# A change to a kernel

A Trainium2 kernel in raw Bass. Each change is traced through the code before it is run; then its result is given, and at the end why.

## The inputs

From the reference program:

~~~python
kernel_name = 'mk_prb_d1_jaxref_r8_6e9a6e'
~~~

The reference program's inputs, by name, type and shape:

~~~text
L0_attn_x: float32 [16, 256, 256]
L0_attn_wq: float32 [256, 256]
L0_attn_wk: float32 [256, 256]
L0_attn_wv: float32 [256, 256]
L0_attn_wo: float32 [256, 256]
L0_attn_fq1_w: float32 [16, 16]
L0_attn_fq1_b: float32 [16]
L0_attn_fq2_w: float32 [16, 16]
L0_attn_fq2_b: float32 [16]
L0_attn_fk1_w: float32 [16, 16]
L0_attn_fk1_b: float32 [16]
L0_attn_fk2_w: float32 [16, 16]
L0_attn_fk2_b: float32 [16]
L0_attn_norm_w: float32 [16]
L0_ffn_router_w: float32 [8, 256]
L0_ffn_gate_w: float32 [8, 512, 256]
L0_ffn_up_w: float32 [8, 512, 256]
L0_ffn_down_w: float32 [8, 256, 512]
~~~

## The kernel

This version passes the check below. Parts that the changes do not touch are left out, as marked.

~~~python
from contextlib import ExitStack
import concourse.bass as bass
from concourse import mybir
from concourse.alu_op_type import AluOpType as ALU
F32 = mybir.dt.float32
F32R = mybir.dt.float32r
BF16 = mybir.dt.bfloat16
I32 = mybir.dt.int32
U32 = mybir.dt.uint32
ACT = mybir.ActivationFunctionType
X_AXIS = mybir.AxisListType.X
P = 128
NT = 4096
D = 256
KC = D // P
BLK = 512
NBLK = NT // BLK
TT = BLK // P
DK = 16
HH = P // DK
PAIRS = HH // 2
NE = 8
# ... lines 23 to 27 left out
AUG = D + NE
FT = 256
SUB = FT // P
MAX_TILES = NT // FT
WE = KC * NI * 2 + IC * D
# ... lines 33 to 38 stand in the diff
        self.eng, self.sem, self.base, self.n = eng, sem, base, 0
    def link(self, ins):
# ... lines 41 to 47 stand in the diff
            return ctx.enter_context(nc.sbuf_tensor(name, shape, dt))
        def ps(name, shape, dt=F32):
            return ctx.enter_context(nc.psum_tensor(name, shape, dt))
# ... lines 51 to 56 left out
        ident = sb("ident", [P, P])
        head_mask = sb("head_mask", [P, HH, DK])
        head_mean = sb("head_mean", [P, P])
        causal = sb("causal", [P, P])
        before = sb("before", [P, P], BF16)
        ones_bf = sb("ones_bf", [P, P], BF16)
# ... lines 63 to 65 left out
        lower_e = sb("lower_e", [P, NE, NE])
        parity = sb("parity", [P, 2])
        parity_b = sb("parity_b", [P, 2])
        eps = sb("eps", [P, 1])
        bq2 = sb("bq2", [P, 1])
# ... lines 71 to 81 stand in the diff
        w_lo = [sb(f"w_lo{i}", [P, WE], F32R) for i in range(2)]
        base = sb("base", [P, TT + 1, NE])
        from_end = sb("from_end", [P, TT])
        tile_no = sb("tile_no", [P, TT])
        idx_acc = sb("idx_acc", [P, NE, 2, NT // P])
# ... lines 87 to 89 left out
        def sb1(name, shape, dt=F32):
            return ph1.enter_context(nc.sbuf_tensor(name, shape, dt))
# ... lines 92 to 98 left out
        ln_o = sb1("ln_o", [P, 2, BLK])
        slot_i = sb1("slot_i", [P, TT, NE], I32)
        lo_i = sb1("lo_i", [P, TT, NE], I32)
        xna = sb1("xna", [P, TT, AUG])
        xT_hi = sb1("xT_hi", [P, KC, BLK], F32R)
        xT_lo = sb1("xT_lo", [P, KC, BLK], F32R)
        t2q = sb1("t2q", [P, 2, BLK])
        t2k = sb1("t2k", [P, 2, 2, BLK])
        q = sb1("q", [P, 2, BLK])
        kz = sb1("kz", [P, 2, 2, BLK])
        kf = sb1("kf", [P, 2, 2, P])
# ... lines 110 to 116 stand in the diff
        on_hi = sb1("on_hi", [P, 2, BLK], F32R)
        on_lo = sb1("on_lo", [P, 2, BLK], F32R)
        xr = sb1("xr", [P, TT, D])
        yout = sb1("yout", [P, TT, D])
        lg = sb1("lg", [P, TT, NE])
# ... lines 122 to 130 left out
        sel = sb1("sel", [P, TT, NE], BF16)
# ... lines 132 to 135 left out
        oh_hi = sb1("oh_hi", [P, TT * NE, NT // P])
        oh_rhs = sb1("oh_rhs", [P, TT * NE, 2, NT // P], BF16)
# ... lines 138 to 146 left out
        gT_hi = sb2("gT_hi", [P, KC, FT], F32R)
        gT_lo = sb2("gT_lo", [P, KC, FT], F32R)
        sg = sb2("sg", [P, IC, FT])
        h = sb2("h", [P, IC, FT])
        h_hi = sb2("h_hi", [P, IC, FT], F32R)
# ... lines 152 to 162 stand in the diff
                 "gi_step gathered xg_free ghi_ok glo_ok gu_ps silu_ok h_free hhi_ok hlo_ok y_ps ya_ok yd_ok "
# ... lines 164 to 177 stand in the diff
        block = ctx.enter_context(nc.Block())
        @block.sync
# ... lines 180 to 188 stand in the diff
                if not last:
                    sp.wait_ge(xn_ok, s + 1)
                    sp.dma_start(xa[:, :, :], x_blk[s + 1]).then_inc(x_in, DMA)
                sp.wait_ge(o_free, 2 * s + 2)
                sp.dma_start(xr[:, :, :], x_blk[s]).then_inc(xr_in, DMA)
                sp.wait_ge(w_ok, s + 1)
                sp.dma_start(table_blk[s], xna[:, :, :]).then_inc(table_in, DMA)
                sp.wait_ge(y_ok, 2 * s + 2)
                sp.dma_start(out_blk[s], yout[:, :, :]).then_inc(yout_free, DMA)
# ... lines 198 to 200 left out
            for e in range(1, NE):
                sp.wait_ge(wsplit, PIECES * e)
                sp.dma_start(w_raw[:, :], wffn[e]).then_inc(w_in, DMA)
        @block.gpsimd
        def _(pool):
            g = nc.gpsimd
            g.memset(ident[:, :], 0.0).then_inc(pool_step, 1)
            g.memset(head_mask[:, :, :], 1.0).then_inc(pool_step, 1)
            g.memset(causal[:, :], 1.0).then_inc(pool_step, 1)
            g.memset(before[:, :], 1.0).then_inc(pool_step, 1)
            g.memset(lower_e[:, :, :], 1.0).then_inc(pool_step, 1)
            pool.wait_ge(pool_step, 5)
# ... lines 213 to 216 left out
            g.affine_select(out=causal[:, :], in_=causal[:, :], compare_op=ALU.is_ge, fill=0.0,
                            base=0, pattern=[[1, P]], channel_multiplier=-1).then_inc(pool_step, 1)
            g.affine_select(out=before[:, :], in_=before[:, :], compare_op=ALU.is_ge, fill=0.0,
                            base=-1, pattern=[[1, P]], channel_multiplier=-1).then_inc(pool_step, 1)
            g.affine_select(out=lower_e[:, :, :], in_=lower_e[:, :, :], compare_op=ALU.is_ge, fill=0.0,
                            base=-1, pattern=[[1, NE], [-1, NE]], channel_multiplier=0).then_inc(pool_step, 1)
            pool.wait_ge(pool_step, 10)
            g.affine_select(out=head_mask[:, :, :], in_=head_mask[:, :, :], compare_op=ALU.is_ge, fill=0.0,
                            base=DK - 1, pattern=[[DK, HH], [0, DK]], channel_multiplier=-1).then_inc(pool_step, 1)
            pool.wait_ge(pool_step, 11)
# ... lines 227 to 238 left out
            g.memset(vz[:, :, :, :, :], 0.0)
            g.memset(yout[:, :, :], 0.0).then_inc(yout_free, DMA)
            g.tensor_scalar(head_mean[:, :], head_mask[:, :, :].rearrange("p h d -> p (h d)"), 1.0 / DK, None,
# ... lines 242 to 261 stand in the diff
                for half in range(2):
# ... lines 263 to 272 stand in the diff
                wlo = w_lo[par][:, bass.ds(c0, PW)]
                link(g.tensor_copy(whi, raw))
                g.tensor_tensor(wlo, raw, whi.bitcast(F32), ALU.subtract).then_inc(wsplit, 1)
            step = pool.alloc_register("pool_steps")
            pool.reg_mov(step, b_reg)
            def link(ins):
                ins.then_inc(pool_step, 1)
                pool.wait_ge(pool_step, pool.snap(step) + 1)
                pool.reg_add(step, step, 1)
                pool.sem_inc(pool_gate, 1)
            pool.wait_ge(w_in, DMA)
# ... lines 284 to 286 left out
            pool.wait_ge(table_in, DMA * NBLK)
            pool.wait_ge(yout_free, DMA * (NBLK + 1))
# ... lines 289 to 322 left out
            with pool.Fori(0, NE // 2) as ep:
                for par in range(2):
# ... lines 325 to 343 left out
                    for piece in range(1, PIECES):
                        with pool.If(n + PIECES - pool.snap(pieces) < piece + 1):
                            pool.wait_ge(w_free, ep * 2 + (par + 1))
                            pool.wait_ge(w_in, (ep * 2 + (par + 2)) * DMA)
# ... lines 348 to 354 left out
            pool.wait_ge(scattered, (pool.snap(done) + 1) * (SUB * DMA))
        @block.scalar
        def _(act):
            a = nc.scalar
            for f in range(4):
                act.wait_ge(fused_ps, f + 1)
                a.activation(wqk_hi[:, f, :, :].rearrange("p c n -> p (c n)"), A[f][:, :], ACT.Copy).then_inc(setup_act, 1)
            def token_rstd(s):
                act.wait_ge(var_ok, s + 1)
                a.activation(ln_x[:, :], var_eps[:, :], ACT.Ln).then_inc(ln_x_ok, 1)
                act.wait_ge(ln_x_ok, s + 1)
# ... lines 366 to 411 stand in the diff
            done = act.alloc_register("act_tiles")
            act.reg_mov(done, 0)
            def tokens_hi(n):
                act.wait_ge(xg_free, n + 2)
                a.activation(gT_hi[:, :, :].rearrange("p c t -> p (c t)"), A[0][:, :], ACT.Copy).then_inc(ghi_ok, 1)
            tokens_hi(0)
            with act.Fori(0, NE // 2) as ep:
                for par in range(2):
                    n = act.value_load(n_tiles[0:1, bass.ds(ep * 2 + par, 1)], min_val=1, max_val=MAX_TILES)
                    with act.Fori(0, n):
                        t = act.snap(done, min_val=0, max_val=NE * MAX_TILES - 1)
                        for ic in range(IC):
# ... lines 424 to 426 left out
                            a.activation(h_hi[:, ic, :], h[:, ic, :], ACT.Copy).then_inc(hhi_ok, 1)
                        tokens_hi(t + 1)
                        act.wait_ge(y_ps, t * SUB + 1)
                        act.wait_ge(scattered, (t + 3) * (SUB * DMA))
                        a.activation(ybuf[:, 0, :], O[0][:, 0:D], ACT.Copy,
                                     scale=w_tok[:, bass.ds(t * (SUB * NE) + (ep * 2 + par), 1)]).then_inc(ya_ok, 1)
                        act.reg_add(done, done, 1)
        @block.vector
        def _(dve):
            v = nc.vector
            c0 = Chain(dve, setup_dve)
            dve.wait_ge(loads, 3 * DMA)
            dve.wait_ge(masks, 1)
            for f in range(4):
                v.tensor_tensor(feat[:, f, :].rearrange("p (h d) -> p h d", h=HH), head_mask[:, :, :],
                                smalls[:, f * DK:(f + 1) * DK].unsqueeze(1).to_broadcast([P, HH, DK]),
                                ALU.mult).then_inc(feat_ok, 1)
            for par in range(2):
                last = v.tensor_reduce(parity[:, par:par + 1], head_mask[:, par:HH:2, 0:1].rearrange("p h d -> p d h"),
                                       axis=X_AXIS, op=ALU.add)
            c0.link(last)
# ... lines 448 to 460 stand in the diff
                                       wqk_hi[:, f, :, :].rearrange("p c n -> p (c n)").bitcast(F32), ALU.subtract)
                last.then_inc(fused_ok, 1)
            v.memset(mx[:, :], 0.0).then_inc(o_free, 2)
            chain_reg = dve.alloc_register("dve_base")
            dve.reg_mov(chain_reg, 0)
            def norm_stats(s, chain):
                dve.wait_ge(x_in, DMA * s + DMA)
                for t in range(TT):
                    last = v.bn_stats(stats[:, t, :], xa[:, t, :])
                chain.link(last)
                dve.sem_inc(dve_gate, 1)
                for t in range(TT):
                    last = v.bn_aggr(mv[:, t, :], stats[:, t, :])
                chain.link(last)
                v.tensor_scalar(var_eps[:, :], mv[:, :, 1], LN_EPS, None, ALU.add).then_inc(var_ok, 1)
# ... lines 476 to 481 left out
            def norm_apply(s, first=False):
                if not first:
                    dve.wait_ge(table_in, DMA * s)
                    dve.wait_ge(xt_ps, KC * s)
                for t in range(TT):
                    last = v.tensor_scalar(xna[:, t, 0:D], xa[:, t, :], mv[:, t, 0:1], rstd_x[:, t:t + 1],
                                           ALU.subtract, ALU.mult)
                last.then_inc(xn_ok, 1)
# ... lines 490 to 499 stand in the diff
                v.tensor_tensor(ls[:, :, :], lg[:, :, :], mx[:, :].unsqueeze(2).to_broadcast([P, TT, NE]),
                                ALU.subtract).then_inc(ls_ok, 1)
            def softmax_tail(s, chain):
                dve.wait_ge(ex_ok, s + 1)
                chain.link(v.tensor_reduce(sm[:, :], ex[:, :, :], axis=X_AXIS, op=ALU.add))
# ... lines 505 to 516 left out
            def choose(s, chain):
                chain.link(v.tensor_reduce(cum[:, :, :], c_gt[:, :, :, :], axis=X_AXIS, op=ALU.add))
                chain.link(v.tensor_scalar(keep[:, :, :], cum[:, :, :], TOP_P, None, ALU.is_le))
                v.tensor_copy(sel[:, :, :], keep[:, :, :]).then_inc(sel_ok, 1)
                v.tensor_tensor(xna[:, :, D:AUG], pr[:, :, :], keep[:, :, :], ALU.mult).then_inc(w_ok, 1)
            def slots(s, chain):
# ... lines 523 to 526 left out
                v.tensor_tensor(slot[:, :, :], A[2][:, 0:TT * NE].rearrange("p (t e) -> p t e", t=TT),
                                base[:, 0:TT, :], ALU.add).then_inc(rank_ok, 1)
# ... lines 529 to 539 left out
                v.tensor_tensor(oh_hi[:, :, :], hi_iota[:, :].unsqueeze(1).to_broadcast([P, n, NT // P]),
                                hi.unsqueeze(2).to_broadcast([P, n, NT // P]), ALU.is_equal).then_inc(slot_ok, 1)
                v.tensor_scalar(from_end[:, :], from_end[:, :], float(-BLK), None, ALU.add)
                chain.link(v.tensor_copy(base[:, 0, :], base[:, TT, :]))
            def one_hot(s, t):
                ins = v.tensor_tensor(oh_lo[:, t * NE:(t + 1) * NE, :], lo_iota[:, :].unsqueeze(1).to_broadcast([P, NE, P]),
                                      slot_lo[:, t, :].unsqueeze(2).to_broadcast([P, NE, P]), ALU.is_equal)
                if t == TT - 1:
                    ins.then_inc(lo_ok, 1)
            def head_norm(s, half, chain):
                dve.wait_ge(ro_ok, 2 * s + half + 1)
# ... lines 551 to 593 stand in the diff
                v.tensor_tensor(idx_acc[:, :, :, :].rearrange("p e a n -> p (e a n)"),
                                A[3][:, :], idx_acc[:, :, :, :].rearrange("p e a n -> p (e a n)"),
# ... lines 596 to 609 stand in the diff
            chain = Chain(dve, dve_step, None)
            norm_stats(0, chain)
# ... lines 612 to 618 stand in the diff
            block_step(NBLK - 1, True)
            chain = Chain(dve, dve_step, dve.snap(chain_reg))
            dve.wait_ge(idx_ok, NBLK)
            dve.wait_ge(table_in, DMA * NBLK)
            dve.wait_ge(yout_free, DMA * (NBLK + 1))
# ... lines 624 to 637 left out
            def tokens_lo(n):
                dve.wait_ge(ghi_ok, n + 1)
                v.tensor_tensor(gT_lo[:, :, :].rearrange("p c t -> p (c t)"), A[0][:, :],
                                gT_hi[:, :, :].rearrange("p c t -> p (c t)").bitcast(F32), ALU.subtract).then_inc(glo_ok, 1)
# ... lines 642 to 644 left out
            with dve.Fori(0, NE // 2) as ep:
                for par in range(2):
                    n = dve.value_load(n_tiles[0:1, bass.ds(ep * 2 + par, 1)], min_val=1, max_val=MAX_TILES)
                    with dve.Fori(0, n):
                        t = dve.snap(done, min_val=0, max_val=NE * MAX_TILES - 1)
                        for ic in range(IC):
# ... lines 651 to 653 left out
                            v.tensor_tensor(h_lo[:, ic, :], h[:, ic, :], h_hi[:, ic, :].bitcast(F32),
                                            ALU.subtract).then_inc(hlo_ok, 1)
                        tokens_lo(t + 1)
                        dve.wait_ge(y_ps, t * SUB + 2)
                        dve.wait_ge(scattered, (t + 3) * (SUB * DMA))
                        v.tensor_scalar(ybuf[:, 1, :], O[1][:, 0:D],
                                        w_tok[:, bass.ds(t * (SUB * NE) + (NE + par) + ep * 2, 1)], None,
                                        ALU.mult).then_inc(yd_ok, 1)
                        dve.reg_add(done, done, 1)
        @block.tensor
        def _(pe):
            mm = nc.tensor.matmul
            def product(out_ap, l_hi, l_lo, r_hi, r_lo, n, k):
                mm(out_ap, l_hi, r_hi, start=(k == 0), stop=False)
                mm(out_ap, l_hi, r_lo, start=False, stop=False)
                return mm(out_ap, l_lo, r_hi, start=False, stop=(k == n - 1))
            pe.wait_ge(natural, DMA)
            for f in range(4):
                pe.wait_ge(feat_ok, f + 1)
                for kc in range(KC):
                    for hc in range(2):
                        last = mm(A[f][:, kc * D + hc * P:kc * D + hc * P + P], nat[:, f // 2, hc, kc * P:(kc + 1) * P],
                                  feat[:, f, :], start=True, stop=True)
                last.then_inc(fused_ps, 1)
# ... lines 678 to 706 stand in the diff
                    pe.wait_ge(qk_ok, 6 * s + 3 * half + 3)
                rows = slice(32 * g, 32 * g + 32)
                for t in range(2):
# ... lines 710 to 722 stand in the diff
                    tok = slice((2 * b + 1) * P, (2 * b + 2) * P)
                    mm(O[half][:, tok], kv[:, half, b, :], q[:, half, tok], start=True, stop=True, skip_group_check=True)
                pe.wait_ge(s_ok, NGROUP * s + i + 1)
                for t in range(2):
# ... lines 727 to 790 stand in the diff
                    for t in range(TT):
                        n = t * NE + e
# ... lines 793 to 811 stand in the diff
            pe.nop().then_inc(xg_free, 1)
            pe.nop().then_inc(w_free, 1)
            pe.wait_ge(tab_ok, 1)
            pe.wait_ge(o_free, 2 * NBLK + 2)
            done = pe.alloc_register("pe_tiles")
            pe.reg_mov(done, 0)
            def tokens(n):
                pe.wait_ge(gathered, n * (SUB * DMA) + SUB * DMA)
# ... lines 820 to 826 left out
            with pe.Fori(0, NE // 2) as ep:
                for par in range(2):
# ... lines 829 to 831 left out
                    with pe.Fori(0, n):
# ... lines 833 to 845 left out
                        for ic in range(IC):
                            pe.wait_ge(hlo_ok, t * IC + (ic + 1))
                            w = slice(down0 + ic * D, down0 + (ic + 1) * D)
                            for sub in range(SUB):
                                tok = slice(sub * P, (sub + 1) * P)
# ... lines 851 to 855 left out
                    pe.wait_ge(y_ps, pe.snap(done) * SUB)
                    pe.nop().then_inc(w_free, 1)
def kernel(**inputs):
# ... lines 859 to 862 left out
    by_row = lambda w: w.reshape(KC, P, -1).transpose(1, 0, 2)
    heads = lambda v: np.tile(v, (HH, 1))
    arrays = {
        "x": a["x"].reshape(NT, D),
# ... lines 867 to 874 stand in the diff
    }
    arrays = {n: np.ascontiguousarray(v) for n, v in arrays.items()}
    nc = bacc.Bacc("TRN2", target_bir_lowering=False, num_devices=1)
# ... lines 878 to 880 left out
    build(nc, out=out, **args)
    r = run_bass_kernel_spmd(nc, [arrays], core_ids=[0])
    return r.results[0]["out"].reshape(inputs["L0_attn_x"].shape)
~~~

## The check

Each version is built for the chip and then run in the instruction-level simulator with its race detector on. The run must end, and the outputs must be finite and agree with the reference within bounds. A version can fail by a data race, a semaphore race, a deadlock, NaN or inf, wrong values, a read of memory that it has not written, or a refusal by the build. The simulator fills memory that was never written with NaN and refuses most reads of bytes that still belong to an earlier tile. The race detector takes semaphore waits and drains, with what follows from them, as order. Queue order serves between TensorE's matmuls and transposes, except in the row-tile case below; on another engine it does not order a compute instruction's write after an earlier compute instruction's read, whatever the distance. It also counts as data races, when nothing orders them, two engines on one PSUM bank and 32-partition quadrant, reads included; two matmuls from different row tiles of one tiling mode into one bank and quadrant; and two Pool instructions in which different Q7 cores both read or both write the same 16 partitions, the cores being counted from each operand's start partition. A wait on an engine's compute instruction covers its earlier compute instructions. Most reads of SBUF or PSUM bytes last written under another tensor's name are refused, padding included.

## Change 1, to the kernel above

~~~diff
--- before.py
+++ after.py
@@ -33,6 +33,7 @@
 PIECES = 4
 PW = WE // PIECES
 NGROUP = 2 * 2 * PAIRS
+NS = 4
 DMA = 16
 class Chain:
     def __init__(self, eng, sem, base=None):
@@ -41,7 +42,7 @@
         ins.then_inc(self.sem, 1)
         self.n += 1
         self.eng.wait_ge(self.sem, self.n if self.base is None else self.base + self.n)
-def build(nc, x, wqk_nat, small, wvo, router, wffn, out):
+def build(nc, x, wqk_nat, small, wvr, wo, wffn, out):
     ctx = ExitStack()
     with ctx:
         def sb(name, shape, dt=F32):
@@ -71,11 +72,10 @@
         smalls = sb("smalls", [P, 4 * DK + 5])
         wqk_hi = sb("wqk_hi", [P, 4, KC, D], F32R)
         wqk_lo = sb("wqk_lo", [P, 4, KC, D], F32R)
-        wvo_hi = sb("wvo_hi", [P, 2, KC, D], F32R)
-        wvo_lo = sb("wvo_lo", [P, 2, KC, D], F32R)
-        rt_raw = sb("rt_raw", [P, KC, NE])
-        rt_hi = sb("rt_hi", [P, KC, NE], F32R)
-        rt_lo = sb("rt_lo", [P, KC, NE], F32R)
+        wvr_hi = sb("wvr_hi", [P, KC, AUG], F32R)
+        wvr_lo = sb("wvr_lo", [P, KC, AUG], F32R)
+        wo_hi = sb("wo_hi", [P, KC, D], F32R)
+        wo_lo = sb("wo_lo", [P, KC, D], F32R)
         feat = sb("feat", [P, 4, P])
         w_raw = sb("w_raw", [P, WE])
         w_hi = [sb(f"w_hi{i}", [P, WE], F32R) for i in range(2)]
@@ -110,7 +110,7 @@
         k_tok = sb1("k_tok", [P, 2, 2, P])
         kv = sb1("kv", [P, 2, 2, P])
         vz = sb1("vz", [P, TT, 2 * PAIRS, 4, DK])
-        s_sb = sb1("s_sb", [P, 2, 4, P])
+        s_sb = sb1("s_sb", [P, NS, 4, P])
         sq = sb1("sq", [P, 2, BLK])
         rstd_o = sb1("rstd_o", [P, 2, BLK])
         on = sb1("on", [P, 2, BLK])
@@ -152,11 +152,14 @@
         h_lo = sb2("h_lo", [P, IC, FT], F32R)
         ybuf = sb2("ybuf", [P, SUB, D])
         w_tok = sb2("w_tok", [P, (NE * MAX_TILES + 1) * SUB * NE])
-        A = [ps(f"A{i}", [P, 512]) for i in range(4)]
+        A_all = ps("A_all", [P, 4, 512])
+        A = [A_all[:, i, :] for i in range(4)]
         S = [ps(f"S{i}", [P, 512]) for i in range(2)]
+        scores_banks = S + A[0:2]
+        values_banks = [A[2], A[3], A[0], A[1]]
         O = [ps(f"O{i}", [P, 512]) for i in range(2)]
         names = ("loads natural masks feat_ok fused_ps fused_ok split_ok setup_dve setup_act "
-                 "x_in xn_ok xt_ps xhi_ok xlo_ok lg_ps lg_ok proj_ps t2_ok qk_ok v_ok kf_ok kt_ps kt_ok kv_ps kv_ok "
+                 "x_in xn_ok xt_ps xhi_ok xlo_ok lg_ok proj_ps t2_ok qk_ok v_ps v_ok kf_ok kt_ps kt_ok kv_ps kv_ok "
                  "s_ps s_ok pv_ps sq_ok ms_ps ro_ok var_ok rs0_ok ln_x_ok ln_o_ok on_ok onhi_ok onlo_ok wo_ps o_free xr_in yout_free y_ok "
                  "ls_ok ex_ok sel_ok rank_ps rank_ok slot_ok lo_ok oh_ok idx_ps idx_ok w_ok table_in "
                  "dve_step pool_step act_step tab_ok w_in wsplit w_free "
@@ -164,14 +167,15 @@
                  "wt_ok scattered pool_gate dve_gate pe_gate")
         sems = {n: sem(n) for n in names.split()}
         (loads, natural, masks, feat_ok, fused_ps, fused_ok, split_ok, setup_dve, setup_act,
-         x_in, xn_ok, xt_ps, xhi_ok, xlo_ok, lg_ps, lg_ok, proj_ps, t2_ok, qk_ok, v_ok, kf_ok, kt_ps, kt_ok, kv_ps, kv_ok,
+         x_in, xn_ok, xt_ps, xhi_ok, xlo_ok, lg_ok, proj_ps, t2_ok, qk_ok, v_ps, v_ok, kf_ok, kt_ps, kt_ok, kv_ps, kv_ok,
          s_ps, s_ok, pv_ps, sq_ok, ms_ps, ro_ok, var_ok, rs0_ok, ln_x_ok, ln_o_ok, on_ok, onhi_ok, onlo_ok, wo_ps, o_free, xr_in, yout_free, y_ok,
          ls_ok, ex_ok, sel_ok, rank_ps, rank_ok, slot_ok, lo_ok, oh_ok, idx_ps, idx_ok, w_ok, table_in,
          dve_step, pool_step, act_step, tab_ok, w_in, wsplit, w_free,
          gi_step, gathered, xg_free, ghi_ok, glo_ok, gu_ps, silu_ok, h_free, hhi_ok, hlo_ok, y_ps, ya_ok, yd_ok,
          wt_ok, scattered, pool_gate, dve_gate, pe_gate) = [sems[n] for n in names.split()]
         nat = w_raw[:, 0:2 * KC * D].rearrange("p (m c k) -> p m c k", m=2, c=KC)
-        vo_raw = w_raw[:, 2 * KC * D:4 * KC * D].rearrange("p (m c k) -> p m c k", m=2, c=KC)
+        wvr_raw = w_raw[:, 2 * KC * D:2 * KC * D + KC * AUG].rearrange("p (c k) -> p c k", c=KC)
+        wo_raw = w_raw[:, 2 * KC * D + KC * AUG:3 * KC * D + KC * AUG].rearrange("p (c k) -> p c k", c=KC)
         down0 = 2 * KC * NI
         def bank_gu(ic):
             return (A[1], A[2], A[3], S[0])[ic]
@@ -180,9 +184,9 @@
         def _(sp):
             sp.dma_start(xa[:, :, :], x_blk[0]).then_inc(x_in, DMA)
             sp.dma_start(smalls[:, :], small).then_inc(loads, DMA)
-            sp.dma_start(rt_raw[:, :, :], router).then_inc(loads, DMA)
             sp.dma_start(nat, wqk_nat).then_inc(natural, DMA)
-            sp.dma_start(vo_raw, wvo).then_inc(loads, DMA)
+            sp.dma_start(wvr_raw, wvr).then_inc(loads, DMA)
+            sp.dma_start(wo_raw, wo).then_inc(loads, DMA)
             sp.wait_ge(split_ok, 2)
             sp.dma_start(w_raw[:, :], wffn[0]).then_inc(w_in, DMA)
             def block_step(s, last):
@@ -242,20 +246,21 @@
                             ALU.mult).then_inc(masks, 1)
             b_reg = pool.alloc_register("pool_base")
             pool.reg_mov(b_reg, 11)
-            def block_step(s):
-                chain = Chain(pool, pool_step, pool.snap(b_reg))
+            def first_keys(s):
                 for half in range(2):
                     pool.wait_ge(qk_ok, 6 * s + 3 * half + 3)
                     first = [kz[:, half, par, :].rearrange("p (b c m) -> p b c m", b=2, c=2)[:, :, 0, :]
                              for par in range(2)]
                     g.tensor_tensor(kf[:, half, :, :], first[0], first[1], ALU.add).then_inc(kf_ok, 1)
+            def block_step(s, last):
+                chain = Chain(pool, pool_step, pool.snap(b_reg))
                 pool.wait_ge(slot_ok, s + 1)
                 pool.sem_inc(pool_gate, 1)
                 g.tensor_scalar(oh_rhs[:, :, 0, :], oh_hi[:, :, :], part[:, 0:1], None, ALU.mult)
                 for t in range(TT):
-                    last = g.tensor_scalar(oh_rhs[:, t * NE:(t + 1) * NE, 1, :], oh_hi[:, t * NE:(t + 1) * NE, :],
+                    one_hots = g.tensor_scalar(oh_rhs[:, t * NE:(t + 1) * NE, 1, :], oh_hi[:, t * NE:(t + 1) * NE, :],
                                            tile_no[:, t:t + 1], None, ALU.mult)
-                last.then_inc(oh_ok, 1)
+                one_hots.then_inc(oh_ok, 1)
                 pool.wait_ge(oh_ok, s + 1)
                 pool.sem_inc(pool_gate, 1)
                 chain.link(g.tensor_scalar(tile_no[:, :], tile_no[:, :], float(TT), None, ALU.add))
@@ -263,10 +268,13 @@
                     pool.wait_ge(onhi_ok, 2 * s + half + 1)
                     g.tensor_tensor(on_lo[:, half, :], on[:, half, :], on_hi[:, half, :].bitcast(F32),
                                     ALU.subtract).then_inc(onlo_ok, 1)
+                if not last:
+                    first_keys(s + 1)
                 pool.reg_add(b_reg, b_reg, chain.n)
+            first_keys(0)
             with pool.Fori(0, NBLK - 1) as s:
-                block_step(s)
-            block_step(NBLK - 1)
+                block_step(s, False)
+            block_step(NBLK - 1, True)
             def split_piece(par, c0):
                 raw = w_raw[:, bass.ds(c0, PW)]
                 whi = w_hi[par][:, bass.ds(c0, PW)]
@@ -366,46 +374,51 @@
                 a.activation(rstd_x[:, :], ln_x[:, :], ACT.Exp, scale=-0.5).then_inc(rs0_ok, 1)
             def head_rstd(s, half):
                 act.wait_ge(ms_ps, 2 * s + half + 1)
-                a.activation(ln_o[:, half, :], (A[0] if half == 0 else A[2])[:, :], ACT.Ln, bias=eps[:, 0:1]).then_inc(ln_o_ok, 1)
+                a.activation(ln_o[:, half, :], A[3 - half][:, :], ACT.Ln, bias=eps[:, 0:1]).then_inc(ln_o_ok, 1)
                 act.wait_ge(ln_o_ok, 2 * s + half + 1)
                 a.activation(rstd_o[:, half, :], ln_o[:, half, :], ACT.Exp, scale=-0.5).then_inc(ro_ok, 1)
+            def heads_hi(s, half):
+                act.wait_ge(on_ok, 2 * s + half + 1)
+                a.activation(on_hi[:, half, :], on[:, half, :], ACT.Copy).then_inc(onhi_ok, 1)
             def front(s):
                 for c in range(KC):
                     act.wait_ge(xt_ps, KC * s + c + 1)
-                    a.activation(xT_hi[:, c, :], A[c][:, :], ACT.Copy).then_inc(xhi_ok, 1)
-            def block_step(s, last):
+                    a.activation(xT_hi[:, c, :], S[c][:, :], ACT.Copy).then_inc(xhi_ok, 1)
+            def second_maps(s):
                 for half in range(2):
-                    act.wait_ge(proj_ps, 6 * s + 2 * half + 1)
-                    if not last or True:
-                        a.activation(t2q[:, half, :], A[1][:, :], ACT.Identity, bias=bq2[:, 0:1],
-                                     scale=DK ** -0.5).then_inc(t2_ok, 1)
-                    act.wait_ge(proj_ps, 6 * s + 2 * half + 2)
+                    act.wait_ge(proj_ps, 4 * s + 2 * half + 1)
+                    a.activation(t2q[:, half, :], A[1][:, :], ACT.Identity, bias=bq2[:, 0:1],
+                                 scale=DK ** -0.5).then_inc(t2_ok, 1)
+                    act.wait_ge(proj_ps, 4 * s + 2 * half + 2)
                     for par in range(2):
                         a.activation(t2k[:, half, par, :], A[3][:, :], ACT.Identity, bias=parity_b[:, par:par + 1],
                                      scale=parity[:, par:par + 1]).then_inc(t2_ok, 1)
-                for i in range(2):
-                    act.wait_ge(proj_ps, 6 * s + 5 + i)
-                    for j in range(2):
-                        o = vz[:, 2 * i + j, :, 0:4:3, :]
-                        last_v = a.activation(o, A[i][:, j * D:(j + 1) * D].rearrange("p (g e d) -> p g e d", e=2, d=DK),
-                                              ACT.Copy)
-                    last_v.then_inc(v_ok, 1)
+            def block_step(s, last):
+                for t in range(TT):
+                    act.wait_ge(v_ps, TT * s + t + 1)
+                    a.activation(vz[:, t, :, 0:4:3, :], values_banks[t][:, 0:D].rearrange("p (g e d) -> p g e d", e=2, d=DK),
+                                 ACT.Copy).then_inc(v_ok, 1)
                 act.wait_ge(kt_ps, s + 1)
                 a.activation(k_tok[:, :, :, :].rearrange("p a b m -> p (a b m)"), A[2][:, :], ACT.Copy).then_inc(kt_ok, 1)
                 act.wait_ge(ls_ok, s + 1)
                 a.activation(ex[:, :, :], ls[:, :, :], ACT.Exp).then_inc(ex_ok, 1)
-                for half in range(2):
-                    act.wait_ge(pv_ps, NGROUP * s + NGROUP // 2 * (half + 1))
-                    a.activation(sq[:, half, :], O[half][:, :], ACT.Square).then_inc(sq_ok, 1)
-                    if half == 1 and not last:
-                        front(s + 1)
-                    head_rstd(s, half)
-                    act.wait_ge(on_ok, 2 * s + half + 1)
-                    a.activation(on_hi[:, half, :], on[:, half, :], ACT.Copy).then_inc(onhi_ok, 1)
-                    if half == 0 and not last:
-                        token_rstd(s + 1)
+                if not last:
+                    token_rstd(s + 1)
+                act.wait_ge(pv_ps, NGROUP * s + NGROUP // 2)
+                a.activation(sq[:, 0, :], O[0][:, :], ACT.Square).then_inc(sq_ok, 1)
+                head_rstd(s, 0)
+                heads_hi(s, 0)
+                if not last:
+                    front(s + 1)
+                act.wait_ge(pv_ps, NGROUP * s + NGROUP)
+                a.activation(sq[:, 1, :], O[1][:, :], ACT.Square).then_inc(sq_ok, 1)
+                head_rstd(s, 1)
+                heads_hi(s, 1)
+                if not last:
+                    second_maps(s + 1)
             token_rstd(0)
             front(0)
+            second_maps(0)
             with act.Fori(0, NBLK - 1) as s:
                 block_step(s, False)
             block_step(NBLK - 1, True)
@@ -448,13 +461,13 @@
             v.tensor_scalar(parity_b[:, :], parity[:, :], smalls[:, 4 * DK + 3:4 * DK + 4], None, ALU.mult)
             v.tensor_scalar(bq2[:, :], smalls[:, 4 * DK + 1:4 * DK + 2], DK ** -0.5, None, ALU.mult)
             for c in range(KC):
-                last = v.tensor_scalar(vo_raw[:, 1, c, :], vo_raw[:, 1, c, :], smalls[:, 4 * DK + 4:4 * DK + 5], None,
+                last = v.tensor_scalar(wo_raw[:, c, :], wo_raw[:, c, :], smalls[:, 4 * DK + 4:4 * DK + 5], None,
                                        ALU.mult)
             c0.link(last)
-            v.tensor_copy(wvo_hi[:, :, :, :], vo_raw)
-            c0.link(v.tensor_copy(rt_hi[:, :, :], rt_raw[:, :, :]))
-            v.tensor_tensor(wvo_lo[:, :, :, :], vo_raw, wvo_hi[:, :, :, :].bitcast(F32), ALU.subtract).then_inc(split_ok, 1)
-            v.tensor_tensor(rt_lo[:, :, :], rt_raw[:, :, :], rt_hi[:, :, :].bitcast(F32), ALU.subtract)
+            v.tensor_copy(wvr_hi[:, :, :], wvr_raw)
+            c0.link(v.tensor_copy(wo_hi[:, :, :], wo_raw))
+            v.tensor_tensor(wvr_lo[:, :, :], wvr_raw, wvr_hi[:, :, :].bitcast(F32), ALU.subtract)
+            v.tensor_tensor(wo_lo[:, :, :], wo_raw, wo_hi[:, :, :].bitcast(F32), ALU.subtract).then_inc(split_ok, 1)
             for f in range(4):
                 dve.wait_ge(setup_act, f + 1)
                 last = v.tensor_tensor(wqk_lo[:, f, :, :].rearrange("p c n -> p (c n)"), A[f][:, :],
@@ -490,10 +503,25 @@
             def front_tail(s):
                 for c in range(KC):
                     dve.wait_ge(xhi_ok, KC * s + c + 1)
-                    v.tensor_tensor(xT_lo[:, c, :], A[c][:, :], xT_hi[:, c, :].bitcast(F32), ALU.subtract).then_inc(xlo_ok, 1)
-            def logits_copy(s, chain):
-                dve.wait_ge(lg_ps, s + 1)
-                v.tensor_copy(lg[:, :, :].rearrange("p t e -> p (t e)"), A[3][:, 0:TT * NE]).then_inc(lg_ok, 1)
+                    v.tensor_tensor(xT_lo[:, c, :], S[c][:, :], xT_hi[:, c, :].bitcast(F32), ALU.subtract).then_inc(xlo_ok, 1)
+            def logits_out(s):
+                dve.wait_ge(v_ok, TT * s + 2)
+                v.tensor_copy(lg[:, 0:2, :], A_all[:, 2:4, D:AUG])
+                dve.wait_ge(v_ok, TT * s + 4)
+                v.tensor_copy(lg[:, 2:4, :], A_all[:, 0:2, D:AUG]).then_inc(lg_ok, 1)
+            def queries_keys(s):
+                for half in range(2):
+                    dve.wait_ge(t2_ok, 6 * s + 3 * half + 1)
+                    v.scalar_tensor_tensor(q[:, half, :], A[0][:, :], smalls[:, 4 * DK:4 * DK + 1], t2q[:, half, :],
+                                           ALU.add, ALU.mult).then_inc(qk_ok, 1)
+                    for par in range(2):
+                        dve.wait_ge(t2_ok, 6 * s + 3 * half + 2 + par)
+                        v.scalar_tensor_tensor(kz[:, half, par, :], A[2][:, :], smalls[:, 4 * DK + 2:4 * DK + 3],
+                                               t2k[:, half, par, :], ALU.add, ALU.mult).then_inc(qk_ok, 1)
+            def masked_scores(s, i):
+                dve.wait_ge(s_ps, NGROUP * s + i + 1)
+                v.tensor_tensor(s_sb[:, i % NS, :, :], scores_banks[i % NS][:, :].rearrange("p (n c) -> p n c", n=4),
+                                causal[:, :].unsqueeze(1).to_broadcast([P, 4, P]), ALU.mult).then_inc(s_ok, 1)
             def softmax_head(s, chain):
                 dve.wait_ge(lg_ok, s + 1)
                 chain.link(v.tensor_reduce(mx[:, :], lg[:, :, :], axis=X_AXIS, op=ALU.max))
@@ -551,43 +579,35 @@
                 v.tensor_tensor(on[:, half, :], O[half][:, :], rstd_o[:, half, :], ALU.mult).then_inc(on_ok, 1)
             def block_step(s, last):
                 chain = Chain(dve, dve_step, dve.snap(chain_reg))
-                for half in range(2):
-                    dve.wait_ge(t2_ok, 6 * s + 3 * half + 1)
-                    v.scalar_tensor_tensor(q[:, half, :], A[0][:, :], smalls[:, 4 * DK:4 * DK + 1], t2q[:, half, :],
-                                           ALU.add, ALU.mult).then_inc(qk_ok, 1)
-                    for par in range(2):
-                        dve.wait_ge(t2_ok, 6 * s + 3 * half + 2 + par)
-                        v.scalar_tensor_tensor(kz[:, half, par, :], A[2][:, :], smalls[:, 4 * DK + 2:4 * DK + 3],
-                                               t2k[:, half, par, :], ALU.add, ALU.mult).then_inc(qk_ok, 1)
-                dve.wait_ge(kv_ps, s + 1)
-                v.tensor_tensor(kv[:, :, :, :].rearrange("p a b m -> p (a b) m"),
-                                A[3][:, :].rearrange("p (n m) -> p n m", n=4),
-                                head_mask[:, :, :].rearrange("p h d -> p (h d)").unsqueeze(1).to_broadcast([P, 4, P]),
-                                ALU.mult).then_inc(kv_ok, 1)
+                logits_out(s)
                 for i in range(NGROUP):
-                    dve.wait_ge(s_ps, NGROUP * s + i + 1)
-                    v.tensor_tensor(s_sb[:, i % 2, :, :], S[i % 2][:, :].rearrange("p (n c) -> p n c", n=4),
-                                    causal[:, :].unsqueeze(1).to_broadcast([P, 4, P]), ALU.mult).then_inc(s_ok, 1)
+                    masked_scores(s, i)
                     if i == 1:
+                        dve.wait_ge(kv_ps, s + 1)
+                        v.tensor_tensor(kv[:, :, :, :].rearrange("p a b m -> p (a b) m"),
+                                        A[3][:, :].rearrange("p (n m) -> p n m", n=4),
+                                        head_mask[:, :, :].rearrange("p h d -> p (h d)").unsqueeze(1).to_broadcast([P, 4, P]),
+                                        ALU.mult).then_inc(kv_ok, 1)
+                    if i == 2:
                         softmax_head(s, chain)
-                    if i == 2:
+                    if i == 3:
                         softmax_tail(s, chain)
-                    if i == 3:
+                    if i == 4:
                         ranked_before(chain)
-                    if i == 4:
+                    if i == 5:
                         choose(s, chain)
-                    if i == 5:
+                    if i == 6 and not last:
+                        norm_stats(s + 1, chain)
+                    if i == 7:
                         slots(s, chain)
-                    if 6 <= i < 6 + TT:
-                        one_hot(s, i - 6)
-                    if i == 10:
-                        head_norm(s, 0, chain)
-                    if i == 11 and not last:
-                        norm_stats(s + 1, chain)
-                    if i == 12 and not last:
+                    if i == 8 and not last:
                         norm_refine(s + 1, chain)
+                    if 9 <= i < 9 + TT:
+                        one_hot(s, i - 9)
                     if i == 13 and not last:
                         norm_apply(s + 1)
+                    if i == 14:
+                        head_norm(s, 0, chain)
                 if not last:
                     front_tail(s + 1)
                 dve.wait_ge(idx_ps, s + 1)
@@ -596,14 +616,13 @@
                                 ALU.add).then_inc(idx_ok, 1)
                 head_norm(s, 1, chain)
                 if not last:
-                    logits_copy(s + 1, chain)
+                    queries_keys(s + 1)
                 dve.wait_ge(xr_in, DMA * s + DMA)
                 dve.wait_ge(yout_free, DMA * s + DMA)
                 for i in range(2):
                     dve.wait_ge(wo_ps, 2 * s + i + 1)
-                    o = v.tensor_tensor(yout[:, 2 * i:2 * i + 2, :], O[i][:, :].rearrange("p (t d) -> p t d", t=2),
-                                        xr[:, 2 * i:2 * i + 2, :], ALU.add)
-                    o.then_inc(y_ok, 1)
+                    v.tensor_tensor(yout[:, 2 * i:2 * i + 2, :], O[i][:, :].rearrange("p (t d) -> p t d", t=2),
+                                    xr[:, 2 * i:2 * i + 2, :], ALU.add).then_inc(y_ok, 1)
                 chain.link(v.memset(stats[:, 0, 0:1], 0.0))
                 v.memset(stats[:, 0, 1:2], 0.0).then_inc(o_free, 2)
                 dve.reg_add(chain_reg, chain_reg, chain.n)
@@ -612,7 +631,7 @@
             norm_refine(0, chain)
             norm_apply(0, True)
             front_tail(0)
-            logits_copy(0, chain)
+            queries_keys(0)
             dve.reg_mov(chain_reg, chain.n)
             with dve.Fori(0, NBLK - 1) as s:
                 block_step(s, False)
@@ -678,29 +697,30 @@
             pe.wait_ge(fused_ps, 4)
             pe.nop().then_inc(split_ok, 1)
             pe.wait_ge(fused_ok, 4)
-            def transposes(s, first=False):
+            def transposes(s, c):
                 pe.wait_ge(xn_ok, s + 1)
-                if not first:
-                    pe.wait_ge(on_ok, 2 * s - 1)
-                for c in range(KC):
-                    for t in range(TT):
-                        last = nc.tensor.transpose(A[c][:, t * P:(t + 1) * P], xna[:, t, c * P:(c + 1) * P], ident[:, :])
-                    last.then_inc(xt_ps, 1)
-            def logits(s, first=False):
-                pe.wait_ge(xlo_ok, KC * s + KC)
-                if not first:
-                    pe.wait_ge(idx_ok, s)
                 for t in range(TT):
-                    for c in range(KC):
-                        tok = slice(t * P, (t + 1) * P)
-                        last = product(A[3][:, t * NE:(t + 1) * NE], xT_hi[:, c, tok], xT_lo[:, c, tok],
-                                       rt_hi[:, c, :], rt_lo[:, c, :], KC, c)
-                last.then_inc(lg_ps, 1)
+                    last = nc.tensor.transpose(S[c][:, t * P:(t + 1) * P], xna[:, t, c * P:(c + 1) * P], ident[:, :])
+                last.then_inc(xt_ps, 1)
             def project(bank, f, half):
                 w = slice(half * P, (half + 1) * P)
                 for c in range(KC):
                     last = product(bank[:, :], wqk_hi[:, f, c, w], wqk_lo[:, f, c, w], xT_hi[:, c, :], xT_lo[:, c, :], KC, c)
                 return last
+            def projections(s, first=False):
+                pe.wait_ge(xlo_ok, KC * s + KC)
+                for half in range(2):
+                    if half == 1:
+                        pe.wait_ge(qk_ok, 6 * s + 1)
+                    project(A[0], 0, half)
+                    project(A[1], 1, half).then_inc(proj_ps, 1)
+                    if half == 1:
+                        pe.wait_ge(qk_ok, 6 * s + 3)
+                    elif not first:
+                        pe.wait_ge(ln_o_ok, 2 * s)
+                        pe.wait_ge(idx_ok, s)
+                    project(A[2], 2, half)
+                    project(A[3], 3, half).then_inc(proj_ps, 1)
             def scores(s, i):
                 half, b, g = i // 8, i // 4 % 2, i % 4
                 if i % 8 == 0:
@@ -710,13 +730,12 @@
                     tok = slice((2 * b + t) * P, (2 * b + t + 1) * P)
                     for par in range(2):
                         n = 2 * t + par
-                        last = mm(S[i % 2][:, n * P:(n + 1) * P], kz[rows, half, par, tok], q[rows, half, tok],
+                        last = mm(scores_banks[i % NS][:, n * P:(n + 1) * P], kz[rows, half, par, tok], q[rows, half, tok],
                                   start=True, stop=True, tile_position=(32 * g, 0))
                 last.then_inc(s_ps, 1)
             def values(s, i):
                 half, b, g = i // 8, i // 4 % 2, i % 4
                 if i == 0:
-                    pe.wait_ge(v_ok, 2 * s + 2)
                     pe.wait_ge(kv_ok, s + 1)
                     pe.wait_ge(o_free, 2 * s + 2)
                 if i % 4 == 0:
@@ -727,64 +746,16 @@
                     tok = slice((2 * b + t) * P, (2 * b + t + 1) * P)
                     for par in range(2):
                         w = vz[:, 2 * b + t, half * PAIRS + g, 2 * par:2 * par + 2, :].rearrange("p a d -> p (a d)")
-                        last = mm(O[half][32 * g:32 * g + 32, tok], w, s_sb[:, i % 2, 2 * t + par, :],
+                        last = mm(O[half][32 * g:32 * g + 32, tok], w, s_sb[:, i % NS, 2 * t + par, :],
                                   start=False, stop=True, skip_group_check=True, tile_position=(0, 32 * g))
                 last.then_inc(pv_ps, 1)
             def mean_squares(s, half):
                 pe.wait_ge(sq_ok, 2 * s + half + 1)
                 if half == 1:
                     pe.wait_ge(rank_ok, s + 1)
-                mm((A[0] if half == 0 else A[2])[:, :], head_mean[:, :], sq[:, half, :], start=True,
-                   stop=True).then_inc(ms_ps, 1)
-            def block_step(s, last):
-                pe.wait_ge(lg_ok, s + 1)
-                for half in range(2):
-                    if half == 1:
-                        pe.wait_ge(qk_ok, 6 * s + 1)
-                    project(A[0], 0, half)
-                    project(A[1], 1, half).then_inc(proj_ps, 1)
-                    if half == 1:
-                        pe.wait_ge(qk_ok, 6 * s + 3)
-                    project(A[2], 2, half)
-                    project(A[3], 3, half).then_inc(proj_ps, 1)
-                pe.wait_ge(qk_ok, 6 * s + 4)
-                for t in range(TT):
-                    tok = slice(t * P, (t + 1) * P)
-                    for c in range(KC):
-                        o = product(A[t // 2][:, t % 2 * D:(t % 2 + 1) * D], xT_hi[:, c, tok], xT_lo[:, c, tok],
-                                    wvo_hi[:, 0, c, :], wvo_lo[:, 0, c, :], KC, c)
-                    if t % 2:
-                        o.then_inc(proj_ps, 1)
-                pe.wait_ge(kf_ok, 2 * s + 2)
-                pe.wait_ge(qk_ok, 6 * s + 6)
-                for half in range(2):
-                    for b in range(2):
-                        o = nc.tensor.transpose(A[2][:, (2 * half + b) * P:(2 * half + b + 1) * P], kf[:, half, b, :],
-                                                ident[:, :])
-                o.then_inc(kt_ps, 1)
-                scores(s, 0)
-                scores(s, 1)
-                pe.wait_ge(kt_ok, s + 1)
-                pe.wait_ge(v_ok, 2 * s + 2)
-                for half in range(2):
-                    for b in range(2):
-                        rhs = vz[:, 2 * b, half * PAIRS:(half + 1) * PAIRS, 0:4:3, :]
-                        o = mm(A[3][:, (2 * half + b) * P:(2 * half + b + 1) * P], k_tok[:, half, b, :], rhs,
-                               start=True, stop=True)
-                o.then_inc(kv_ps, 1)
-                for i in range(NGROUP):
-                    values(s, i)
-                    if i + 2 < NGROUP:
-                        scores(s, i + 2)
-                    if i == 5:
-                        pe.wait_ge(sel_ok, s + 1)
-                        chosen = sel[:, :, :].rearrange("p t e -> p (t e)")
-                        mm(A[2][:, 0:TT * NE], before[:, :], chosen, start=True, stop=True)
-                        mm(A[2][:, TT * NE:2 * TT * NE], ones_bf[:, :], chosen, start=True, stop=True).then_inc(rank_ps, 1)
-                    if i == 8:
-                        mean_squares(s, 0)
-                if not last:
-                    transposes(s + 1)
+                mm(A[3 - half][:, :], head_mean[:, :], sq[:, half, :], start=True, stop=True).then_inc(ms_ps, 1)
+            def slot_tokens(s):
+                pe.wait_ge(ln_o_ok, 2 * s + 1)
                 pe.wait_ge(oh_ok, s + 1)
                 pe.wait_ge(lo_ok, s + 1)
                 for e in range(NE):
@@ -793,19 +764,64 @@
                         o = mm(A[3][:, e * 64:(e + 1) * 64], oh_lo[:, n, :],
                                oh_rhs[:, n, :, :].rearrange("p a n -> p (a n)"), start=(t == 0), stop=(t == TT - 1))
                 o.then_inc(idx_ps, 1)
-                mean_squares(s, 1)
-                if not last:
-                    logits(s + 1)
+            def output_projection(s):
                 pe.wait_ge(onlo_ok, 2 * s + 2)
                 for t in range(TT):
                     tok = slice(t * P, (t + 1) * P)
                     for half in range(2):
                         o = product(O[t // 2][:, t % 2 * D:(t % 2 + 1) * D], on_hi[:, half, tok], on_lo[:, half, tok],
-                                    wvo_hi[:, 1, half, :], wvo_lo[:, 1, half, :], 2, half)
+                                    wo_hi[:, half, :], wo_lo[:, half, :], 2, half)
                     if t % 2:
                         o.then_inc(wo_ps, 1)
-            transposes(0, True)
-            logits(0, True)
+            def block_step(s, last):
+                for t in range(TT):
+                    tok = slice(t * P, (t + 1) * P)
+                    if t == 0:
+                        pe.wait_ge(qk_ok, 6 * s + 6)
+                    for c in range(KC):
+                        o = product(values_banks[t][:, 0:AUG], xT_hi[:, c, tok], xT_lo[:, c, tok],
+                                    wvr_hi[:, c, :], wvr_lo[:, c, :], KC, c)
+                    o.then_inc(v_ps, 1)
+                scores(s, 0)
+                pe.wait_ge(kf_ok, 2 * s + 2)
+                pe.wait_ge(v_ok, TT * s + TT)
+                pe.wait_ge(lg_ok, s + 1)
+                for half in range(2):
+                    for b in range(2):
+                        o = nc.tensor.transpose(A[2][:, (2 * half + b) * P:(2 * half + b + 1) * P], kf[:, half, b, :],
+                                                ident[:, :])
+                o.then_inc(kt_ps, 1)
+                scores(s, 1)
+                scores(s, 2)
+                pe.wait_ge(kt_ok, s + 1)
+                for half in range(2):
+                    for b in range(2):
+                        rhs = vz[:, 2 * b, half * PAIRS:(half + 1) * PAIRS, 0:4:3, :]
+                        o = mm(A[3][:, (2 * half + b) * P:(2 * half + b + 1) * P], k_tok[:, half, b, :], rhs,
+                               start=True, stop=True)
+                o.then_inc(kv_ps, 1)
+                scores(s, 3)
+                for i in range(NGROUP):
+                    values(s, i)
+                    if i + NS < NGROUP:
+                        scores(s, i + NS)
+                    if i == 3:
+                        pe.wait_ge(sel_ok, s + 1)
+                        chosen = sel[:, :, :].rearrange("p t e -> p (t e)")
+                        mm(A[2][:, 0:TT * NE], before[:, :], chosen, start=True, stop=True)
+                        mm(A[2][:, TT * NE:2 * TT * NE], ones_bf[:, :], chosen, start=True, stop=True).then_inc(rank_ps, 1)
+                    if i == 9:
+                        mean_squares(s, 0)
+                    if 12 <= i < 12 + KC and not last:
+                        transposes(s + 1, i - 12)
+                slot_tokens(s)
+                mean_squares(s, 1)
+                if not last:
+                    projections(s + 1)
+                output_projection(s)
+            for c in range(KC):
+                transposes(0, c)
+            projections(0, True)
             with pe.Fori(0, NBLK - 1) as s:
                 block_step(s, False)
             block_step(NBLK - 1, True)
@@ -867,8 +883,8 @@
         "wqk_nat": np.stack([by_row(a["wq"]), by_row(a["wk"])], 1),
         "small": np.concatenate([heads(a[n].T) for n in ("fq1_w", "fq2_w", "fk1_w", "fk2_w")]
                                 + [heads(a[n][:, None]) for n in ("fq1_b", "fq2_b", "fk1_b", "fk2_b", "norm_w")], 1),
-        "wvo": np.stack([by_row(a["wv"].T), by_row(a["wo"].T)], 1),
-        "router": by_row(a["router_w"].T),
+        "wvr": by_row(np.concatenate([a["wv"].T, a["router_w"].T], 1)),
+        "wo": by_row(a["wo"].T),
         "wffn": np.concatenate([
             w.transpose(0, 2, 1).reshape(NE, -1, P, w.shape[1]).transpose(0, 2, 1, 3).reshape(NE, P, -1)
             for w in (a["gate_w"], a["up_w"], a["down_w"])], 2),
~~~

### Trace

1. The hunks, in diff order.
   - NS = 4 is added.
   - The `build` arguments become `wvr, wo`.
   - `wvo_*` and `rt_*` are replaced by `wvr_hi/lo` [P,2,264] and `wo_hi/lo` [P,2,256].
   - `s_sb` grows from 2 to 4 slots.
   - A0..A3 become views of one `A_all` [P,4,512]. `scores_banks` = S0,S1,A0,A1 and `values_banks` = A2,A3,A0,A1.
   - `lg_ps` is replaced by `v_ps`.
   - The raw views in `w_raw` and the SP loads change.
   - Pool's key sum moves into `first_keys`.
   - ACT: `head_rstd` reads A[3-half], `front` reads S, `second_maps` moves to the end of the block, and the value copies run per token tile.
   - DVE: the setup splits change, `front_tail` reads S, `logits_out` and `queries_keys` are added, and the side work moves to other `i`.
   - PE: everything is reordered.
   - Host arrays change.

2. Setup. `loads` receives smalls, wvr and wo: three times 16, matching `wait_ge(loads, 3 * DMA)`. The views end at column 1024+528+512 = 2064. The old ones ended at 2048, and `WE` = KC*NI*2+IC*D. With NI = 128*IC that is 768*IC. The old view needed at least 2048, so IC >= 3 and WE >= 2304. `c0.link` after the `wo_hi` copy covers the `wvr_hi` copy, so both lo subtractions read finished data. `split_ok` sits on the last subtraction and PE adds the second count, so the `wffn[0]` load follows all readers. PE sees the splits through `fused_ok`. The host shapes are [P,2,264] and [P,2,256], which match.

3. Space. PSUM is 4+2+2 = 8 banks. In SBUF the weights go from 8384 to 8320 bytes and `s_sb` adds 4096, a net of +4032. With WE = 3072, the printed persistent tensors sum to about 93.5 KB: five weight buffers 61440, wqk 16384, wvr/wo 8320, feat 2048, idx_acc 2048, small rest. The phase-1 tensors, with guesses for omitted ones such as `xa` and `oh_lo`, come to about 116 KB. That is near 210,000 bytes against about 212,800. Several declarations are left out, so the total cannot be closed; the printed lines show no overflow.

4. Operand rules. The value product writes 264 fp32 = 1056 bytes, inside one bank. `A_all[:, 2:4, D:AUG]` is [P,2,8] across two banks. The Trainium skill's Advanced Engine Details page says one instruction may read several PSUM banks. The order is right: tiles 0,1 sit in A2,A3 and tiles 2,3 in A0,A1. The ACT copy shape [P,8,2,16] matches `(g e d)`.

5. Does the value product overwrite unread projections? PE waits `qk_ok, 6*s+6`. That closes A0 and A2, and through the `t2_ok` waits before it, A1 and A3.

6. Bank reuse afterwards.
   - `scores(s,0)` uses S0, whose transposed x was read before `xlo_ok, KC*s+KC`, awaited in `projections`.
   - The key transpose into A2 follows `v_ok, 4s+4` and `lg_ok`, so both ACT and DVE have left A0..A3. Scores 2 and 3 then enter A0 and A1 safely.
   - kv enters A3 the same way.
   - Rank enters A2 after `kt_ok`.
   - `mean_squares(s,0)` enters A3 after `kv_ok`.
   - `slot_tokens` enters A3 after `ln_o_ok, 2s+1`.
   - `mean_squares(s,1)` enters A2 after `rank_ok`.

7. The four-deep score ring. For i = 0, `values` waits `s_ok` 16s+1, then `scores(4)` takes S0. A middle case: values(7), then scores(11) in A1. Last: values(11), then scores(15) in A1. Slot `s_sb[i % 4]` is rewritten by DVE only after `s_ps` of scores(i), issued after values(i-4) read that slot. A bank keeps the same row tile g = i%4, so no two row tiles meet in a bank.

8. Transposes into S at i = 12 and 13: the last scores in S0 and S1 are i = 12 and 13, and `values` has just awaited `s_ok` 13 and 14. These waits leave no reader.

9. `projections(s+1)`. A0 and A1 last held scores 14 and 15, released by `s_ok` 16s+16. A2 held mean squares, released by `ln_o_ok, 2(s+1)`. A3 held the slot counts, released by `idx_ok, s+1`. Half 1 waits 6s'+1 for A0,A1 and 6s'+3 for A2,A3. At s = 0 these two waits are skipped, and `fused_ok, 4` stands in.

10. Does the new order deadlock?
    - PE stops at i = 3 for `sel_ok`. DVE gives it at i = 5, needing scores 4 and 5, issued at PE i = 0 and 1. Score 7 is issued before that stop, and DVE's slots at 7 need `rank_ps` just after.
    - DVE at i = 1 waits for kv. PE waits only `kt_ok` and issued scores 1 and 2 first. PE's `kv_ok` wait comes after scores(3).
    - DVE at i = 8 needs `rs0_ok`. ACT gives it after `ex` and `var_ok` (DVE i = 6), before waiting on `pv_ps`.
    - PE i = 12 waits `xn_ok`, DVE i = 13. DVE needs score 13 (PE i = 9) and the table DMA, released by `w_ok` at i = 5.
    - DVE i = 14 waits `ro_ok`, resting on mean squares at PE i = 9.
    - ACT `front(s+1)` before the second half needs only transposes issued at 12 and 13.

11. End of the block. DVE runs `front_tail`, idx, `head_norm(1)`, then `queries_keys(s+1)`. PE supplies idx, mean squares, then projections, in step. ACT reaches `second_maps(s+1)` after `on_ok` 2s+2, given before DVE needs `t2_ok`. Pool waits for `onhi_ok`, then `qk_ok`, while PE waits `onlo_ok` only after projections. No cycle appears.

12. SBUF write-after-read. `kz` in s+1 is written after Pool's read, since PE awaited `kf_ok` before it issued the projections behind `t2_ok`. `kf` is rewritten after `qk_ok` of s+1, which follows PE's key transposes. `xT_hi` is rewritten after `xt_ps` of s+1, issued behind the value products. `t2k`, `t2q` are rewritten after `proj_ps` of s+1, with `qk_ok` 6s+6 awaited first. `on`, `on_hi` and `rstd_o` are covered by `onlo_ok`, `wo_ps` and `on_ok`.

13. Same-engine order. DVE reads of `lg`, `mv` and `slot_lo` are separated from later writes by chain waits. `one_hot` starts after the last link in `slots`. Register bases follow `chain.n`, and the final block advances its own count. `norm_refine` and parts of `slots` are left out and unaltered.

14. Semaphores. Per block, `v_ps` and `v_ok` rise 4, `proj_ps` 4, `t2_ok` 6, `qk_ok` 6 and `lg_ok` 1, each by one engine. The waits use these multiples. Before phase 2, PE waits `o_free, 2*NBLK+2`, which also covers A0, A1 and the S banks.

15. Weighing. The riskiest new access is scores 2 and 3 in A0 and A1 right after the values and logits were there, closed by `pe.wait_ge(lg_ok, s + 1)` with `v_ok`. The remaining doubt is the SBUF total. The forecast is a pass.

Verdict before the run: it passes the check (chance of passing: 85 in 100).

### Result

The version passed the check.

## Why change 1 passed

A near version failed with a data race:

~~~text
PsumBankConflict: PSUM bank conflict (core 0): DVE READ(A_all) and the earlier Activation READ(A_all) both use PSUM bank 2, partitions 0-31, and nothing orders them: the earlier instruction is Activation instruction #15 and engine DVE is only synchronized with Activation instructions through #14.
Prior Instruction I-821 : ACT Activation wait:S[v_ps]>=R[Activation_tmp_818] out=[dt.float32@vz_set:[[2048, 128], [64, 8], [48, 2], [1, 16]]] in=[dt.float32@A_all_set+1024:[[2048, 128], [1, 256]], 0, 1, 0] func=ActivationFunctionType.Copy  update:S[v_ok]++1
[cut]
~~~

From that version to this one:

~~~diff
--- before.py
+++ after.py
@@ -259,7 +259,7 @@
                 g.tensor_scalar(oh_rhs[:, :, 0, :], oh_hi[:, :, :], part[:, 0:1], None, ALU.mult)
                 for t in range(TT):
-                    last = g.tensor_scalar(oh_rhs[:, t * NE:(t + 1) * NE, 1, :], oh_hi[:, t * NE:(t + 1) * NE, :],
+                    one_hots = g.tensor_scalar(oh_rhs[:, t * NE:(t + 1) * NE, 1, :], oh_hi[:, t * NE:(t + 1) * NE, :],
                                            tile_no[:, t:t + 1], None, ALU.mult)
-                last.then_inc(oh_ok, 1)
+                one_hots.then_inc(oh_ok, 1)
                 pool.wait_ge(oh_ok, s + 1)
                 pool.sem_inc(pool_gate, 1)
@@ -506,6 +506,7 @@
                     v.tensor_tensor(xT_lo[:, c, :], S[c][:, :], xT_hi[:, c, :].bitcast(F32), ALU.subtract).then_inc(xlo_ok, 1)
             def logits_out(s):
-                dve.wait_ge(v_ps, TT * s + TT)
+                dve.wait_ge(v_ok, TT * s + 2)
                 v.tensor_copy(lg[:, 0:2, :], A_all[:, 2:4, D:AUG])
+                dve.wait_ge(v_ok, TT * s + 4)
                 v.tensor_copy(lg[:, 2:4, :], A_all[:, 0:2, D:AUG]).then_inc(lg_ok, 1)
             def queries_keys(s):
~~~

The easiest place to break is `logits_out`. After `values_banks[t][:, 0:AUG]`, one bank holds both a token tile's values and its logits. ACT reads columns `0:D` and DVE reads columns `D:AUG` of the same bank on the same partitions. Disjoint columns do not help: the check counts two engines on one bank and quadrant, reads included, and the PSUM page measured ScalarE-read against VectorE-read colliding.

The near version waited for `v_ps`, which says only that PE has finished, so ACT and DVE were both free to read. Its message shows this. ACT's `Copy` reads `A_all_set+1024`, which is bank 2 (A2, tile 0), and writes `vz`, while DVE knows ACT only through #14. The DVE instruction is not printed; it is likely the first `lg` copy, from `A_all[:, 2:4, D:AUG]`.

Here `dve.wait_ge(v_ok, TT * s + 2)` puts the ACT reads of banks 2 and 3 first, and `TT * s + 4` those of banks 0 and 1. ACT itself waited for `v_ps`, so PE's writes are covered too. PE then waits for `lg_ok` before reusing the banks.

The near version also let `last` be overwritten in Pool's `block_step`, where `if not last:` now guards `first_keys`. The message does not concern that; its effect alone is not run.

On a chip. No chip run of this version is shown, and a pass in the simulator leaves that open.

The trace in hindsight. The forecast was right. The deciding place was not tested. Step 6 and step 15 use `v_ok` and `lg_ok` only for PE's reuse of the banks; no step asks whether DVE's logits reads are ordered after ACT's value reads.
Step 9, "At s = 0 these two waits are skipped", follows the two `qk_ok` waits, which are never skipped; `first` skips `ln_o_ok` and `idx_ok`.
Step 10, "PE waits only `kt_ok`", holds only between scores 2 and kv: earlier in the block PE also waits for `qk_ok`, `kf_ok`, `v_ok` and `lg_ok`. None depends on DVE's kv step, so no cycle follows.
Step 2 assumed NI = 128*IC. Step 3 guessed omitted tensors and WE = 3072; the build settles that the space suffices. Step 13 rested partly on left-out lines of `slots`.

To carry over. When a change packs two results into one PSUM bank for two engines to read, check that one reader waits for the other's completion semaphore, not just for the matmul's.
